# A change to a kernel

A Trainium2 kernel in raw Bass. Each change is traced through the code before it is run; then its result is given, and at the end why.

## The inputs

From the reference program:

~~~python
kernel_name = 'mk_prb_d1_jaxref_r4_49d362'
~~~

The reference program's inputs, by name, type and shape:

~~~text
L0_attn_x: float32 [4, 512, 512]
L0_attn_Win: float32 [2048, 512]
L0_attn_Wconv: float32 [1024, 1, 4]
L0_attn_bconv: float32 [1024]
L0_attn_Wx: float32 [160, 1024]
L0_attn_Wdt: float32 [1024, 128]
L0_attn_bdt: float32 [1024]
L0_attn_Wout: float32 [512, 1024]
L0_attn_A_log: float32 [1024, 16]
L0_attn_D: float32 [1024]
L0_ffn_w_gating: float32 [2, 512, 2048]
L0_ffn_w_linear: float32 [2048, 512]
~~~

## The kernel

This version passes the check below.

~~~python
from contextlib import ExitStack
import concourse.bass as bass
from concourse import mybir
F32 = mybir.dt.float32
BF16 = mybir.dt.bfloat16
FP8 = mybir.dt.float8e4
U8 = mybir.dt.uint8
ALU = mybir.AluOpType
ACT = mybir.ActivationFunctionType
P = 128
B, L, H = 4, 512, 512
DI, N, TAPS, R = 1024, 16, 4, 128
HID = 2048
T = B * L
HT = H // P
LT = L // P
KU = DI // P
EPS = 1e-5
FP8_MAX = 240.0
Z_CAP = 30.0
C_TAP, C_BCONV, C_BDT, C_D, NCOL = 0, 4, 5, 6, 7
CHUNK = 2048
CHUNKS = (2 * H // P * HID + HID // P * H) // CHUNK
CHUNKS_PER_B = CHUNKS // B
NS = 2
G = N // NS
SLOTS = 4
PRODS = 8
HIDS = (3, 3, 3, 3, 4)
FFN_UNITS, MOST = len(HIDS), max(HIDS)
LIN = {4: (), 5: (0,), 6: (1, 2), 7: (3,)}
LIN_COPIED = {(5, 15): (0,), (6, 12): (1,), (6, 15): (2,), (7, 15): (3,)}
LIN_ADDED = {(6, 2): (0,), (6, 15): (1,), (7, 9): (2,)}
def build(nc, x, xT, win_hs, win_gate, wdt, wx, cols, alog, wffn, wout, outT):
    dram = [nc.dram_tensor(name, shape, dt, kind="Internal").ap() for name, shape, dt in (
        ("xnT_d", [B, P, HT * L], F32), ("xn8_d", [B, P, HT * L], U8), ("unit_d", [B * KU, P, 3 * L], F32),
        ("bc_d", [B, 2 * N, L], F32), ("w8_d", [CHUNKS, P, CHUNK], U8))]
    with ExitStack() as both:
        ident = both.enter_context(nc.sbuf_tensor("ident", [P, P], F32))
        neg_a = both.enter_context(nc.sbuf_tensor("neg_a", [P, KU, N], F32))
        block_a(nc, x, win_hs, wx, wdt, cols, alog, wffn, ident, neg_a, dram)
        block_b(nc, xT, win_gate, wout, outT, ident, neg_a, dram)
def block_a(nc, x, win_hs, wx, wdt, cols, alog, wffn, ident, neg_a, dram):
    xnT_d, xn8_d, unit_d, bc_d, w8_d = dram
    with ExitStack() as ctx:
        def sb(name, shape, dt=F32):
            return ctx.enter_context(nc.sbuf_tensor(name, shape, dt))
        def ps(name, shape):
            return ctx.enter_context(nc.psum_tensor(name, shape, F32))
        def sem(name):
            return ctx.enter_context(nc.semaphore(name))
        x_all = sb("x_all", [P, B * LT, H])
        stats = sb("stats", [P, B * LT, 6])
        moments = sb("moments", [P, B * LT, 2])
        vare, sd, rstd, newton = (sb(n, [P, B * LT]) for n in ("vare", "sd", "rstd", "newton"))
        xn = sb("xn", [P, LT, H])
        xnT = sb("xnT", [P, HT, L])
        xn8 = sb("xn8", [P, HT * L], U8)
        cols_sb = sb("cols_sb", [P, KU, NCOL])
        win_sb = sb("win_sb", [P, KU, HT * P])
        wx_sb = sb("wx_sb", [P, KU, R + 2 * N])
        wdt_sb = sb("wdt_sb", [P, DI])
        conv = sb("conv", [P, 2, L])
        hs = sb("hs", [P, KU, L])
        hsd = sb("hsd", [P, 2, L])
        dtin = sb("dtin", [P, L])
        bc = sb("bc", [2 * N, L])
        soft = sb("soft", [P, 3, L])
        dt_du = sb("dt_du", [P, 2, 2, L])
        wf = sb("wf", [P, CHUNKS_PER_B, CHUNK])
        w8 = sb("w8", [P, CHUNKS_PER_B, CHUNK], U8)
        tp = [ps(f"tp{i}", [P, L]) for i in range(2)]
        proj = [ps(f"proj{i}", [P, L]) for i in range(3)]
        dt_ps = ps("dt_ps", [P, L])
        bc_ps = ps("bc_ps", [P, L])
        z_bank = [ps("z_ps", [P, L]), dt_ps, bc_ps]
        ident_zero, ident_ready = sem("ident_zero"), sem("ident_ready")
        const_loaded, alog_loaded, neg_a_ready = sem("const_loaded"), sem("alog_loaded"), sem("neg_a_ready")
        x_loaded, x_rest_loaded = sem("x_loaded"), sem("x_rest_loaded")
        var_ready, sd_ready = sem("var_ready"), sem("sd_ready")
        xn_ready, xn_used = sem("xn_ready"), sem("xn_used")
        tp_ready, xnT_ready, xnT_stored = sem("tp_ready"), sem("xnT_ready"), sem("xnT_stored")
        xn8_ready, xn8_stored = sem("xn8_ready"), sem("xn8_stored")
        wf_loaded = [sem(f"wf_loaded{i}") for i in range(CHUNKS_PER_B)]
        w8_ready = sem("w8_ready")
        w8_stored = [sem(f"w8_stored{i}") for i in range(CHUNKS_PER_B)]
        proj_ready, tap_ready, conv_ready, hs_ready = sem("proj_ready"), sem("tap_ready"), sem("conv_ready"), sem("hs_ready")
        hsd_ready, hsd_stored = sem("hsd_ready"), [sem(f"hsd_stored{i}") for i in range(2)]
        ssm_ready, ssm_copied, bc_stored = sem("ssm_ready"), sem("ssm_copied"), sem("bc_stored")
        dt_mm, z_ready, exp_done, soft_ready = sem("dt_mm"), sem("z_ready"), sem("exp_done"), sem("soft_ready")
        dt_ready, du_ready = sem("dt_ready"), sem("du_ready")
        dt_du_stored = [sem(f"dt_du_stored{i}") for i in range(2)]
        dve_done = sem("dve_done")
        waited = sem("waited")
        block = ctx.enter_context(nc.Block())
        def row(tensor, n):
            return tensor[bass.ds(n, 1), :, :].rearrange("o p n -> p (o n)")
        @block.sync
        def _(sp):
            def wait(semaphore, value):
                sp.wait_ge(semaphore, value)
                sp.sem_inc(waited, 1)
            for b in range(B):
                sp.dma_start(x_all[:, b * LT:(b + 1) * LT, :], x[b * L:(b + 1) * L, :].rearrange("(t p) h -> p t h", p=P)
                             ).then_inc(x_rest_loaded if b else x_loaded, 16)
                if b == 0:
                    sp.dma_start(win_sb[:, :, :], win_hs).then_inc(const_loaded, 16)
                    sp.dma_start(cols_sb[:, :, :], cols).then_inc(const_loaded, 16)
                    sp.dma_start(wx_sb[:, :, :], wx).then_inc(const_loaded, 16)
                    sp.dma_start(wdt_sb[:, :], wdt).then_inc(const_loaded, 16)
            sp.dma_start(neg_a[:, :, :], alog).then_inc(alog_loaded, 16)
            with sp.Fori(0, B) as b:
                for i in range(CHUNKS_PER_B):
                    wait(w8_ready, b * CHUNKS_PER_B + i + 1)
                    sp.dma_start(wf[:, i, :], row(wffn, b * CHUNKS_PER_B + i)).then_inc(wf_loaded[i], 16)
                wait(xnT_ready, b * HT + HT + 2)
                sp.dma_start(row(xnT_d, b), xnT[:, :, :].rearrange("p k l -> p (k l)")).then_inc(xnT_stored, 16)
                wait(xn8_ready, b + 2)
                sp.dma_start(row(xn8_d, b), xn8[:, :]).then_inc(xn8_stored, 16)
                for i in range(CHUNKS_PER_B):
                    wait(w8_ready, b * CHUNKS_PER_B + i + 1 + CHUNKS_PER_B)
                    sp.dma_start(row(w8_d, b * CHUNKS_PER_B + i), w8[:, i, :]).then_inc(w8_stored[i], 16)
                for k in range(KU):
                    wait(hsd_ready, b * KU + k + 2)
                    sp.dma_start(row(unit_d, b * KU + k)[:, 2 * L:3 * L], hsd[:, k % 2, :]).then_inc(hsd_stored[k % 2], 16)
                wait(ssm_copied, b + 1)
                sp.dma_start(row(bc_d, b), bc[:, :]).then_inc(bc_stored, 16)
                for k in range(KU):
                    wait(du_ready, b * KU + k + 1 + KU)
                    sp.dma_start(row(unit_d, b * KU + k)[:, 0:2 * L], dt_du[:, k % 2, :, :].rearrange("p w l -> p (w l)")
                                 ).then_inc(dt_du_stored[k % 2], 16)
            for stored in [xnT_stored, xn8_stored, bc_stored] + w8_stored:
                wait(stored, 16 * B + 16)
            for stored in hsd_stored + dt_du_stored:
                wait(stored, 16 * B * (KU // 2) + 16)
        @block.gpsimd
        def _(pool):
            nc.gpsimd.memset(ident[:, :], 0.0).then_inc(ident_zero, 1)
            pool.wait_ge(ident_zero, 1)
            nc.gpsimd.affine_select(out=ident[:, :], in_=ident[:, :], compare_op=ALU.not_equal, fill=1.0,
                                    base=0, pattern=[[-1, P]], channel_multiplier=1).then_inc(ident_ready, 1)
            with pool.Fori(0, B) as b:
                pool.wait_ge(xnT_ready, b * HT + HT + 2)
                pool.wait_ge(xn8_stored, b * 16 + 16)
                pool.sem_inc(waited, 1)
                nc.gpsimd.tensor_copy(xn8[:, :].bitcast(FP8), xnT[:, :, :].rearrange("p k l -> p (k l)"),
                                      saturate=False).then_inc(xn8_ready, 1)
                for k in range(KU):
                    pool.wait_ge(dt_ready, b * KU + k + 1 + KU)
                    nc.gpsimd.tensor_tensor(dt_du[:, k % 2, 1, :], dt_du[:, k % 2, 0, :], hs[:, k, :], ALU.mult).then_inc(du_ready, 1)
        @block.vector
        def _(dve):
            STATS_LINKS, CONV_LINKS = 6, 2
            links = [0]
            def link(ins, base=0):
                links[0] += 1
                ins.then_inc(dve_done, 1)
                dve.wait_ge(dve_done, base + links[0])
            def layernorm(first, last, n):
                for t in range(first, last):
                    ins = nc.vector.bn_stats(out=stats[:, t, :], in_=x_all[:, t, :])
                link(ins)
                for t in range(first, last):
                    ins = nc.vector.bn_aggr(out=moments[:, t, :], in_=stats[:, t, :])
                link(ins)
                var, dev, r, step = (a[:, first:last] for a in (vare, sd, rstd, newton))
                nc.vector.tensor_scalar(var, moments[:, first:last, 1], EPS, None, ALU.add).then_inc(var_ready, 1)
                dve.wait_ge(sd_ready, n)
                link(nc.vector.reciprocal(r, dev))
                link(nc.vector.tensor_tensor(step, r, r, ALU.mult))
                link(nc.vector.tensor_tensor(step, step, var, ALU.mult))
                link(nc.vector.tensor_scalar(step, step, -0.5, 1.5, ALU.mult, ALU.add))
                link(nc.vector.tensor_tensor(r, r, step, ALU.mult))
            def normalise(b):
                for t in range(LT):
                    tile = bass.ds(b * LT + t, 1)
                    ins = nc.vector.tensor_scalar(xn[:, t, :], x_all[:, tile, :].rearrange("p o h -> p (o h)"),
                                                  moments[:, tile, 0:1].rearrange("p o c -> p (o c)"), rstd[:, tile],
                                                  ALU.subtract, ALU.mult)
                ins.then_inc(xn_ready, 1)
            dve.sem_inc(w8_ready, CHUNKS_PER_B)
            dve.sem_inc(dt_ready, KU)
            dve.wait_ge(x_loaded, 16)
            layernorm(0, LT, 1)
            normalise(0)
            dve.wait_ge(x_rest_loaded, 16 * (B - 1))
            layernorm(LT, B * LT, 2)
            dve.wait_ge(neg_a_ready, 1)
            nc.vector.tensor_scalar(neg_a[:, :, :], neg_a[:, :, :], -1.0, None, ALU.mult).then_inc(neg_a_ready, 1)
            dve.wait_ge(const_loaded, 64)
            before = links[0]
            with dve.Fori(0, B) as b:
                links[0] = before
                for k in range(KU):
                    dve.wait_ge(tap_ready, b * KU + k + 1)
                    for back in range(1, TAPS):
                        ins = nc.vector.scalar_tensor_tensor(
                            out=conv[:, k % 2, back:L], in0=proj[k % 3][:, 0:L - back],
                            scalar=cols_sb[:, k, C_TAP + TAPS - 1 - back:C_TAP + TAPS - back],
                            in1=conv[:, k % 2, back:L], op0=ALU.mult, op1=ALU.add)
                        if back < TAPS - 1:
                            link(ins, b * (KU * CONV_LINKS))
                    ins.then_inc(conv_ready, 1)
                    if k == 1:
                        dve.wait_ge(xn_used, b + 1)
                        normalise((b + 1) % B)
                    if 2 <= k < 2 + CHUNKS_PER_B:
                        i = k - 2
                        dve.wait_ge(wf_loaded[i], b * 16 + 16)
                        dve.wait_ge(w8_stored[i], b * 16 + 16)
                        dve.sem_inc(waited, 1)
                        nc.vector.tensor_scalar(w8[:, i, :].bitcast(FP8), wf[:, i, :], FP8_MAX, -FP8_MAX,
                                                ALU.min, ALU.max, saturate=False).then_inc(w8_ready, 1)
                assert links[0] == before + KU * CONV_LINKS
                def capped(k):
                    dve.wait_ge(dt_mm, b * KU + k + 1)
                    if k >= 3:
                        dve.wait_ge(dt_ready, b * KU + k - 2 + KU)
                    nc.vector.tensor_scalar(soft[:, k % 3, :], z_bank[k % 3][:, :], cols_sb[:, k, C_BDT:C_BDT + 1], Z_CAP,
                                            ALU.add, ALU.min).then_inc(z_ready, 1)
                capped(0)
                capped(1)
                for k in range(KU):
                    dve.wait_ge(soft_ready, b * KU + k + 1)
                    dve.wait_ge(dt_du_stored[k % 2], b * (16 * KU // 2) + 16 * (k // 2) + 16)
                    nc.vector.scalar_tensor_tensor(
                        out=dt_du[:, k % 2, 0, :], in0=z_bank[k % 3][:, :], scalar=cols_sb[:, k, C_BDT:C_BDT + 1],
                        in1=soft[:, k % 3, :], op0=ALU.add, op1=ALU.max).then_inc(dt_ready, 1)
                    if k + 2 < KU:
                        capped(k + 2)
        @block.scalar
        def _(act):
            def copy_tiles(b, first, last):
                for h in range(first, last):
                    act.wait_ge(tp_ready, b * HT + h + 1)
                    if h == 0:
                        act.wait_ge(xnT_stored, b * 16 + 16)
                        act.wait_ge(xn8_ready, b + 1)
                    nc.scalar.activation(xnT[:, h, :], tp[h % 2][:, :], ACT.Copy).then_inc(xnT_ready, 1)
            act.sem_inc(xnT_ready, 2)
            act.sem_inc(xn8_ready, 1)
            act.sem_inc(du_ready, KU)
            act.sem_inc(hsd_ready, 1)
            act.wait_ge(var_ready, 1)
            nc.scalar.activation(sd[:, 0:LT], vare[:, 0:LT], ACT.Sqrt).then_inc(sd_ready, 1)
            copy_tiles(0, 0, HT)
            act.wait_ge(var_ready, 2)
            nc.scalar.activation(sd[:, LT:], vare[:, LT:], ACT.Sqrt).then_inc(sd_ready, 1)
            act.wait_ge(alog_loaded, 16)
            nc.scalar.activation(neg_a[:, :, :], neg_a[:, :, :], ACT.Exp).then_inc(neg_a_ready, 1)
            act.wait_ge(const_loaded, 64)
            with act.Fori(0, B) as b:
                def newest_tap(k):
                    act.wait_ge(proj_ready, b * KU + k + 1)
                    if k >= 2:
                        act.wait_ge(hs_ready, b * KU + k - 1)
                    nc.scalar.activation(conv[:, k % 2, :], proj[k % 3][:, :], ACT.Identity,
                                         bias=cols_sb[:, k, C_BCONV:C_BCONV + 1],
                                         scale=cols_sb[:, k, C_TAP + TAPS - 1:C_TAP + TAPS]).then_inc(tap_ready, 1)
                def silu(k):
                    act.wait_ge(conv_ready, b * KU + k + 1)
                    act.wait_ge(du_ready, b * KU + k + 1)
                    if k == 0:
                        act.wait_ge(hsd_ready, b * KU + 1)
                    nc.scalar.activation(hs[:, k, :], conv[:, k % 2, :], ACT.Silu).then_inc(hs_ready, 1)
                def skip_term(k):
                    act.wait_ge(hs_ready, b * KU + k + 1)
                    act.wait_ge(hsd_stored[k % 2], b * (16 * KU // 2) + 16 * (k // 2) + 16)
                    nc.scalar.activation(hsd[:, k % 2, :], hs[:, k, :], ACT.Copy,
                                         scale=cols_sb[:, k, C_D:C_D + 1]).then_inc(hsd_ready, 1)
                newest_tap(0)
                for k in range(1, KU):
                    newest_tap(k)
                    if k >= 2:
                        skip_term(k - 2)
                    silu(k - 1)
                copy_tiles(b + 1, 0, 2)
                skip_term(KU - 2)
                silu(KU - 1)
                copy_tiles(b + 1, 2, HT)
                skip_term(KU - 1)
                act.wait_ge(ssm_ready, b + 1)
                act.wait_ge(bc_stored, b * 16 + 16)
                nc.scalar.activation(dtin[:, :], dt_ps[:, :], ACT.Copy)
                nc.scalar.activation(bc[:, :], bc_ps[0:2 * N, :], ACT.Copy).then_inc(ssm_copied, 1)
                nc.scalar.preload_act_table_set("natural_log_exp_and_others")
                for k in range(KU):
                    act.wait_ge(z_ready, b * KU + k + 1)
                    nc.scalar.activation(soft[:, k % 3, :], soft[:, k % 3, :], ACT.Exp).then_inc(exp_done, 1)
                    act.wait_ge(exp_done, b * KU + k + 1)
                    nc.scalar.activation(soft[:, k % 3, :], soft[:, k % 3, :], ACT.Ln, bias=1.0).then_inc(soft_ready, 1)
        @block.tensor
        def _(pe):
            def transposes(b, first, last):
                for h in range(first, last):
                    if h == 0:
                        pe.wait_ge(xn_ready, b + 1)
                    pe.wait_ge(xnT_ready, b * HT + h + 1)
                    for t in range(LT):
                        ins = nc.tensor.transpose(tp[h % 2][:, t * P:(t + 1) * P], xn[:, t, h * P:(h + 1) * P], ident[:, :])
                    ins.then_inc(tp_ready, 1)
            for stored in [xnT_stored, xn8_stored, bc_stored] + w8_stored + hsd_stored + dt_du_stored:
                pe.sem_inc(stored, 16)
            pe.wait_ge(ident_ready, 1)
            transposes(0, 0, HT)
            pe.wait_ge(const_loaded, 64)
            with pe.Fori(0, B) as b:
                def project(k):
                    if k >= 3:
                        pe.wait_ge(conv_ready, b * KU + k - 2)
                    for h in range(HT):
                        ins = nc.tensor.matmul(proj[k % 3][:, :], win_sb[:, k, h * P:(h + 1) * P], xnT[:, h, :],
                                               start=(h == 0), stop=(h == HT - 1))
                        if k == 0 and h == 0:
                            ins.then_inc(xn_used, 1)
                    ins.then_inc(proj_ready, 1)
                def ssm_inputs(k):
                    pe.wait_ge(hs_ready, b * KU + k + 1)
                    if k == 0:
                        pe.wait_ge(dt_ready, b * KU + KU)
                    nc.tensor.matmul(dt_ps[:, :], wx_sb[:, k, 0:R], hs[:, k, :], start=(k == 0), stop=(k == KU - 1))
                    ins = nc.tensor.matmul(bc_ps[0:2 * N, :], wx_sb[:, k, R:R + 2 * N], hs[:, k, :],
                                           start=(k == 0), stop=(k == KU - 1))
                    if k == KU - 1:
                        ins.then_inc(ssm_ready, 1)
                pe.wait_ge(xnT_ready, b * HT + HT + 2)
                project(0)
                project(1)
                for k in range(2, KU):
                    project(k)
                    ssm_inputs(k - 2)
                transposes(b + 1, 0, 2)
                ssm_inputs(KU - 2)
                transposes(b + 1, 2, HT)
                ssm_inputs(KU - 1)
                pe.wait_ge(ssm_copied, b + 1)
                for k in range(KU):
                    if k >= 3:
                        pe.wait_ge(dt_ready, b * KU + k - 2 + KU)
                    nc.tensor.matmul(z_bank[k % 3][:, :], wdt_sb[:, k * P:(k + 1) * P], dtin[:, :],
                                     start=True, stop=True).then_inc(dt_mm, 1)
def pe_pieces(k):
    pieces = [[] for _ in range(N)]
    def group(first, name, h=0):
        for c in range(4):
            pieces[first + c].append((name, h, c))
    if k < FFN_UNITS:
        for i in range(2 * HIDS[k]):
            pieces[i].append(("ffn", i, 0))
    if k < HT:
        group(6 if k == HT - 1 else 10, "out_b", k)
        group(10 if k == HT - 1 else 6, "gate")
    else:
        group(8 if k == HT else 0, "gate")
        for n, h in enumerate(LIN[k]):
            group((6 if k == HT + 1 else 4) + 4 * n, "lin", h)
        group(8 if k == KU - 1 else 12, "out_a", k - HT)
    return pieces
def bank_plan():
    order = []
    for k in range(KU):
        order.append((k, "back", 0))
        for piece in sum(pe_pieces(k), []):
            if piece[2] == 0:
                order.append((k, piece[0], piece[1]))
    plan = {}
    for n, group in enumerate(order):
        twice = [(g, True, i) for i, g in enumerate(order)] + [(g, False, i) for i, g in enumerate(order[:n])]
        plan[group] = (n % 3, [(g, wrapped) for g, wrapped, i in reversed(twice) if i % 3 == n % 3][:3])
    return plan
def block_b(nc, xT, win_gate, wout, outT, ident, neg_a, dram):
    xnT_d, xn8_d, unit_d, bc_d, w8_d = dram
    plan = bank_plan()
    with ExitStack() as ctx:
        def sb(name, shape, dt=F32):
            return ctx.enter_context(nc.sbuf_tensor(name, shape, dt))
        def ps(name, shape):
            return ctx.enter_context(nc.psum_tensor(name, shape, F32))
        def sem(name):
            return ctx.enter_context(nc.semaphore(name))
        b_all = sb("b_all", [P, N, L])
        c_all = sb("c_all", [P, N, L])
        unit = sb("unit", [P, 2, 3, L])
        wgate = sb("wgate", [P, 2, HT * P])
        xnT = sb("xnT_b", [P, HT, L])
        xn8 = sb("xn8_b", [P, HT, L], U8)
        wout_sb = sb("wout_sb", [P, KU, H])
        wlin = sb("wlin", [P, HID // P, H], U8)
        wffn = sb("wffn", [P, 2, MOST, HT, 2, P], U8)
        y2 = sb("y2", [P, KU, L])
        sg = sb("sg", [P, 2, L])
        dbu = sb("dbu", [P, SLOTS, L])
        early = sb("early", [P, SLOTS, L])
        prod = sb("prod", [P, PRODS, L])
        gate_bf = sb("gate_bf", [P, MOST, L], BF16)
        up_bf = sb("up_bf", [P, MOST, L], BF16)
        act8 = sb("act8", [P, HID // P, L], U8)
        ffn_bf = sb("ffn_bf", [P, L], BF16)
        acc = sb("acc", [P, HT, L])
        y_t = sb("y_t", [P, L])
        da = [ps(f"da{i}", [P, L]) for i in range(SLOTS)]
        yT = ps("yT", [P, L])
        mm = [ps(f"mm{i}", [P, L]) for i in range(3)]
        const_loaded = sem("const_loaded_b")
        b_loaded = [sem(f"b_loaded{g}") for g in range(G)]
        c_loaded = [sem(f"c_loaded{g}") for g in range(G)]
        unit_loaded = [sem(f"unit_loaded{i}") for i in range(2)]
        wgate_loaded = [sem(f"wgate_loaded{i}") for i in range(2)]
        wffn_loaded = [sem(f"wffn_loaded{i}") for i in range(2)]
        xnT_loaded, xn8_loaded = sem("xnT_loaded"), sem("xn8_loaded")
        acc_loaded = [sem(f"acc_loaded{h}") for h in range(HT)]
        out_stored = [sem(f"out_stored{h}") for h in range(HT)]
        da_ready, dbu_ready, scanned = sem("da_ready"), sem("dbu_ready"), sem("scanned")
        prod_ready, prod_used = sem("prod_ready"), sem("prod_used")
        y_t_ready, back_mm, y2_ready = sem("y_t_ready"), sem("back_mm"), sem("y2_ready")
        gate_mm, sg_ready = sem("gate_mm"), sem("sg_ready")
        ffn_mm, ffn_copied, gelu_ready = sem("ffn_mm"), sem("ffn_copied"), sem("gelu_ready")
        act_bf_ready, act8_ready = sem("act_bf_ready"), sem("act8_ready")
        lin_mm, lin_copied, lin_added = sem("lin_mm"), sem("lin_copied"), sem("lin_added")
        out_a_mm, out_a_added = sem("out_a_mm"), sem("out_a_added")
        out_b_mm, out_b_added = sem("out_b_mm"), sem("out_b_added")
        waited = sem("waited_b")
        block = ctx.enter_context(nc.Block())
        def ffn_groups(b, k):
            return b * (2 * HID // P) + 2 * sum(HIDS[:k])
        def wffn_loads(b, k):
            return b * (16 * sum(HIDS[k % 2::2])) + 16 * sum(HIDS[k % 2:k + 1:2])
        def bank_read(b, k, name, at):
            if name == "ffn":
                return ffn_copied, ffn_groups(b, k) + at + 1
            if name == "gate":
                return sg_ready, b * KU + k + 1
            if name == "back":
                return y2_ready, b * KU + k
            if name == "out_b":
                return out_b_added, b * HT + k + 1
            return {"lin": lin_copied, "out_a": out_a_added}[name], b * HT + at + 1
        def unit_loads(b, k):
            return b * (16 * KU // 2) + 16 * (k // 2) + 16
        def run_units(eng, body):
            for k in range(HT):
                body(0, k, True)
            with eng.Fori(0, B - 1) as b:
                for k in range(HT, KU):
                    body(b, k, False)
                for k in range(HT):
                    body(b + 1, k, False)
            for k in range(HT, KU):
                body(B - 1, k, False)
        def row(tensor, n):
            return tensor[bass.ds(n, 1), :, :].rearrange("o p n -> p (o n)")
        @block.sync
        def _(sp):
            def wait(semaphore, value):
                sp.wait_ge(semaphore, value)
                sp.sem_inc(waited, 1)
            def load_unit(u, slot):
                sp.dma_start(unit[:, slot, :, :].rearrange("p w l -> p (w l)"), row(unit_d, u)).then_inc(unit_loaded[slot], 16)
            def load_wgate(k):
                sp.dma_start(wgate[:, k % 2, :], win_gate[k]).then_inc(wgate_loaded[k % 2], 16)
            def load_states(b, g, all_, first, loaded):
                src = bc_d[bass.ds(b, 1), first + g * NS:first + (g + 1) * NS, :].rearrange("o n l -> o (n l)")
                sp.dma_start(all_[:, g * NS:(g + 1) * NS, :].rearrange("p n l -> p (n l)"),
                             src.broadcast_to([P, NS * L])).then_inc(loaded[g], 16)
            def load_wffn(k):
                for j in range(HIDS[k]):
                    tile = sum(HIDS[:k]) + j
                    sp.dma_start(wffn[:, k % 2, j, :, :, :].rearrange("p h s c -> p (h s c)"),
                                 w8_d[tile // 2, :, tile % 2 * (CHUNK // 2):(tile % 2 + 1) * (CHUNK // 2)]).then_inc(wffn_loaded[k % 2], 16)
            def load_xnT(b):
                sp.dma_start(xnT[:, :, :].rearrange("p k l -> p (k l)"), row(xnT_d, b)).then_inc(xnT_loaded, 16)
            def load_xn8(b):
                sp.dma_start(xn8[:, :, :].rearrange("p k l -> p (k l)"), row(xn8_d, b)).then_inc(xn8_loaded, 16)
            def load_acc(b, h):
                sp.dma_start(acc[:, h, :], xT[h * P:(h + 1) * P, bass.ds(b * L, L)]).then_inc(acc_loaded[h], 16)
            def store_out(b, h):
                wait(out_b_added, b * HT + h + 1 + HT)
                sp.dma_start(outT[h * P:(h + 1) * P, bass.ds(b * L, L)], acc[:, h, :]).then_inc(out_stored[h], 16)
            load_unit(0, 0)
            load_states(0, 0, b_all, 0, b_loaded)
            load_states(0, 0, c_all, N, c_loaded)
            load_xn8(0)
            load_wffn(0)
            for g in range(1, G):
                load_states(0, g, b_all, 0, b_loaded)
                load_states(0, g, c_all, N, c_loaded)
                if g == 4:
                    load_wgate(0)
                    load_xnT(0)
            load_unit(1, 1)
            load_wgate(1)
            load_wffn(1)
            sp.dma_start(wlin[:, :, :].rearrange("p (c k) h -> p c (k h)", c=4),
                         w8_d[HID // P // 2:CHUNKS, :, :].rearrange("c p n -> p c n")).then_inc(const_loaded, 16)
            sp.dma_start(wout_sb[:, :, :], wout).then_inc(const_loaded, 16)
            for h in range(HT):
                load_acc(0, h)
            def loads(b, k, opening):
                u = b * KU + k
                last_batch = isinstance(b, int) and not opening
                if not (opening and k == 0) and not (last_batch and k == KU - 1):
                    wait(da_ready, u * N)
                    wait(dbu_ready, u * N)
                    wait(prod_used, u * N - N + 1 + PRODS)
                    load_unit(u + 1, (k + 1) % 2)
                    wait(gate_mm, u)
                    load_wgate((k + 1) % KU)
                if k < FFN_UNITS - 1 and not (opening and k == 0):
                    wait(ffn_mm, ffn_groups(b, k))
                    load_wffn(k + 1)
                if k == FFN_UNITS and not last_batch:
                    wait(ffn_mm, ffn_groups(b, k))
                    load_wffn(0)
                    load_xn8(b + 1)
                if k == KU - 1 and not last_batch:
                    for g in range(G):
                        wait(dbu_ready, u * N + (g + 1) * NS)
                        load_states(b + 1, g, b_all, 0, b_loaded)
                        wait(prod_ready, u * N + (g + 1) * NS)
                        load_states(b + 1, g, c_all, N, c_loaded)
                        if g == 4:
                            wait(gate_mm, u + 1)
                            load_xnT(b + 1)
            def outs(b, k):
                store_out(b - 1, k)
                wait(out_stored[k], b * 16)
                load_acc(b, k)
            for k in range(HT):
                loads(0, k, True)
            with sp.Fori(0, B - 1) as b:
                for k in range(HT, KU):
                    loads(b, k, False)
                for k in range(HT):
                    loads(b + 1, k, False)
                    if k >= 1:
                        outs(b + 1, k - 1)
                outs(b + 1, HT - 1)
            for k in range(HT, KU):
                loads(B - 1, k, False)
            for h in range(HT):
                store_out(B - 1, h)
            for h in range(HT):
                wait(out_stored[h], 16 * B)
        @block.scalar
        def _(act):
            def sum_of(u):
                act.wait_ge(prod_used, u * N + N + PRODS)
                nc.scalar.activation(y_t[:, :], yT[:, :], ACT.Copy).then_inc(y_t_ready, 1)
            def body(b, k, opening):
                u = b * KU + k
                before = (k - 1) % KU
                first = opening and k == 0
                for n in range(N):
                    if n == SLOTS and not first:
                        act.wait_ge(gate_mm, u)
                        nc.scalar.activation(sg[:, before % 2, :], mm[plan[(before, "gate", 0)][0]][:, :], ACT.Silu).then_inc(sg_ready, 1)
                        if before < FFN_UNITS:
                            act.wait_ge(ffn_copied, ffn_groups(b, k))
                            tiles = gate_bf[:, 0:HIDS[before], :]
                            nc.scalar.activation(tiles, tiles, ACT.Gelu_apprx_tanh).then_inc(gelu_ready, 1)
                        nc.scalar.preload_act_table_set("natural_log_exp_and_others")
                        sum_of(u - 1)
                    if n == 0:
                        act.wait_ge(unit_loaded[k % 2], unit_loads(b, k))
                    if n >= SLOTS:
                        act.wait_ge(prod_ready, u * N + n - SLOTS + 1)
                    elif not first:
                        act.wait_ge(scanned, u * N - N + n + 1)
                    nc.scalar.activation(da[n % SLOTS][:, :] if n >= SLOTS else early[:, n, :], unit[:, k % 2, 0, :], ACT.Exp,
                                         scale=neg_a[:, k, n:n + 1]).then_inc(da_ready, 1)
                    if k < FFN_UNITS and 0 <= n - 6 < 2 * HIDS[k]:
                        j, s = divmod(n - 6, 2)
                        if j == 0 and s == 0 and not first:
                            act.wait_ge(act8_ready, b * FFN_UNITS + k)
                        act.wait_ge(ffn_mm, ffn_groups(b, k) + n - 6 + 1)
                        nc.scalar.activation((gate_bf, up_bf)[s][:, j, :], mm[plan[(k, "ffn", n - 6)][0]][:, :],
                                             ACT.Copy).then_inc(ffn_copied, 1)
                    for h in LIN_COPIED.get((k, n), ()):
                        act.wait_ge(lin_mm, b * HT + h + 1)
                        act.wait_ge(lin_added, b * HT + h + 1)
                        nc.scalar.activation(ffn_bf[:, :], mm[plan[(k, "lin", h)][0]][:, :], ACT.Copy).then_inc(lin_copied, 1)
            nc.scalar.preload_act_table_set("natural_log_exp_and_others")
            run_units(act, body)
            act.wait_ge(gate_mm, B * KU)
            nc.scalar.activation(sg[:, (KU - 1) % 2, :], mm[plan[(KU - 1, "gate", 0)][0]][:, :], ACT.Silu).then_inc(sg_ready, 1)
            sum_of(B * KU - 1)
        @block.gpsimd
        def _(pool):
            def add_lin(b, h):
                pool.wait_ge(lin_copied, b * HT + h + 1)
                pool.wait_ge(out_a_added, b * HT + h + 1)
                nc.gpsimd.tensor_tensor(acc[:, h, :], acc[:, h, :], ffn_bf[:, :], ALU.add).then_inc(lin_added, 1)
            def body(b, k, opening):
                u = b * KU + k
                for n in range(N):
                    if n == 0:
                        pool.wait_ge(unit_loaded[k % 2], unit_loads(b, k))
                    if k == 0 and n % NS == 0:
                        pool.wait_ge(b_loaded[n // NS], b * 16 + 16)
                    if not (opening and k == 0 and n < SLOTS):
                        pool.wait_ge(scanned, u * N + n - SLOTS + 1)
                    nc.gpsimd.tensor_tensor(dbu[:, n % SLOTS, :], unit[:, k % 2, 1, :], b_all[:, n, :], ALU.mult).then_inc(dbu_ready, 1)
                    for h in LIN_ADDED.get((k, n), ()):
                        add_lin(b, h)
                    if n == 9 and k == 0 and not opening:
                        add_lin(b - 1, HT - 1)
            pool.sem_inc(lin_added, 1)
            run_units(pool, body)
            add_lin(B - 1, HT - 1)
        @block.vector
        def _(dve):
            def times_c(b, k, n):
                u = b * KU + k
                dve.wait_ge(scanned, u * N + n + 1)
                dve.wait_ge(prod_used, u * N + n + 1)
                if k == 0 and n % NS == 0:
                    dve.wait_ge(c_loaded[n // NS], b * 16 + 16)
                nc.vector.tensor_tensor(prod[:, n % PRODS, :], da[n % SLOTS][:, :], c_all[:, n, :], ALU.mult).then_inc(prod_ready, 1)
            def gated(u, k, bank):
                dve.wait_ge(back_mm, u + 1)
                dve.wait_ge(sg_ready, u + 1)
                nc.vector.tensor_tensor(y2[:, k, :], bank[:, :], sg[:, k % 2, :], ALU.mult).then_inc(y2_ready, 1)
            def add_first_half(b, h):
                dve.wait_ge(acc_loaded[h], b * 16 + 16)
                dve.wait_ge(out_a_mm, b * HT + h + 1)
                nc.vector.tensor_tensor(acc[:, h, :], mm[plan[(HT + h, "out_a", h)][0]][:, :], acc[:, h, :],
                                        ALU.add).then_inc(out_a_added, 1)
            def add_second_half(b, h, bank):
                dve.wait_ge(out_b_mm, b * HT + h + 1)
                dve.wait_ge(lin_added, b * HT + h + 2)
                nc.vector.tensor_tensor(acc[:, h, :], bank[:, :], acc[:, h, :], ALU.add).then_inc(out_b_added, 1)
            def body(b, k, opening):
                u = b * KU + k
                first = opening and k == 0
                for n in range(N):
                    dve.wait_ge(da_ready, u * N + n + 1)
                    dve.wait_ge(dbu_ready, u * N + n + 1)
                    if n < SLOTS and not first:
                        dve.wait_ge(prod_ready, u * N - SLOTS + n + 1)
                    nc.vector.tensor_tensor_scan(da[n % SLOTS][:, :], da[n % SLOTS][:, :] if n >= SLOTS else early[:, n, :], dbu[:, n % SLOTS, :], 0.0,
                                                 ALU.mult, ALU.add).then_inc(scanned, 1)
                    if n > 0:
                        times_c(b, k, n - 1)
                    elif k > 0:
                        times_c(b, k - 1, N - 1)
                    elif not opening:
                        times_c(b - 1, KU - 1, N - 1)
                    if n == 2 and 1 <= k < HT and not opening:
                        add_second_half(b - 1, k - 1, mm[plan[(k - 1, "out_b", k - 1)][0]])
                    if n == 4 and 1 <= k <= FFN_UNITS:
                        tiles = gate_bf[:, 0:HIDS[k - 1], :]
                        dve.wait_ge(gelu_ready, b * FFN_UNITS + k)
                        nc.vector.tensor_tensor(tiles, tiles, up_bf[:, 0:HIDS[k - 1], :], ALU.mult).then_inc(act_bf_ready, 1)
                    if n == 5 and 1 <= k <= FFN_UNITS:
                        dve.wait_ge(act_bf_ready, b * FFN_UNITS + k)
                        dve.sem_inc(waited, 1)
                        nc.vector.tensor_scalar(act8[:, sum(HIDS[:k - 1]):sum(HIDS[:k]), :].bitcast(FP8), gate_bf[:, 0:HIDS[k - 1], :],
                                                FP8_MAX, -FP8_MAX, ALU.min, ALU.max, saturate=False).then_inc(act8_ready, 1)
                    if n == 6 and not first:
                        gated(u - 1, (k - 1) % KU, mm[plan[(k, "back", 0)][0]])
                    if n == 3 and k > HT:
                        add_first_half(b, k - HT - 1)
                    if n == 3 and k == 0 and not opening:
                        add_first_half(b - 1, HT - 1)
                    if n == N - 1 and k == HT - 1 and not opening:
                        add_second_half(b - 1, k, mm[plan[(k, "out_b", k)][0]])
            run_units(dve, body)
            times_c(B - 1, KU - 1, N - 1)
            add_first_half(B - 1, HT - 1)
            gated(B * KU - 1, KU - 1, mm[0])
            for h in range(HT):
                add_second_half(B - 1, h, mm[(h + 1) % 3])
        @block.tensor
        def _(pe):
            def back(u, bank):
                pe.wait_ge(y_t_ready, u + 1)
                for t in range(LT):
                    ins = nc.tensor.transpose(bank[:, t * P:(t + 1) * P], y_t[:, t * P:(t + 1) * P], ident[:, :])
                ins.then_inc(back_mm, 1)
            def project_out(bank, h, c, first):
                return nc.tensor.matmul(bank[:, :], wout_sb[:, c, h * P:(h + 1) * P], y2[:, c, :],
                                        start=(c == first), stop=(c == first + KU // 2 - 1))
            def take_bank(b, k, group, opening):
                bank, befores = plan[(k,) + group]
                for (kb, name, at), wrapped in befores:
                    if not (opening and (wrapped or name == "out_b" or (name == "back" and kb == 0))):
                        pe.wait_ge(*bank_read(b - 1 if wrapped else b, kb, name, at))
                        if name != "out_b":
                            break
                return mm[bank]
            group_bank = [None]
            def beside(b, k, piece, opening):
                name, h, c = piece
                if name == "out_b" and opening:
                    return
                if name == "ffn":
                    j, s = divmod(h, 2)
                    if h == 0:
                        pe.wait_ge(wffn_loaded[k % 2], wffn_loads(b, k))
                        if k == 0:
                            pe.wait_ge(xn8_loaded, b * 16 + 16)
                    bank = take_bank(b, k, (name, h), opening)
                    pe.sem_inc(waited, 1)
                    for f in range(HT):
                        ins = nc.tensor.matmul(bank[:, :], wffn[:, k % 2, j, f, s, :].bitcast(FP8), xn8[:, f, :].bitcast(FP8),
                                               start=(f == 0), stop=(f == HT - 1))
                    ins.then_inc(ffn_mm, 1)
                    return
                if c == 0:
                    group_bank[0] = take_bank(b, k, (name, h), opening)
                bank = group_bank[0]
                if name == "gate":
                    if c == 0:
                        pe.wait_ge(wgate_loaded[k % 2], unit_loads(b, k))
                        if k == 0:
                            pe.wait_ge(xnT_loaded, b * 16 + 16)
                    ins = nc.tensor.matmul(bank[:, :], wgate[:, k % 2, c * P:(c + 1) * P], xnT[:, c, :],
                                           start=(c == 0), stop=(c == 3))
                    done = gate_mm
                elif name == "lin":
                    if c == 0:
                        pe.wait_ge(const_loaded, 32)
                        pe.wait_ge(act8_ready, b * FFN_UNITS + FFN_UNITS)
                        pe.sem_inc(waited, 1)
                    for i in range(4 * c, 4 * c + 4):
                        ins = nc.tensor.matmul(bank[:, :], wlin[:, i, h * P:(h + 1) * P].bitcast(FP8), act8[:, i, :].bitcast(FP8),
                                               start=(i == 0), stop=(i == HID // P - 1))
                    done = lin_mm
                elif name == "out_a":
                    if c == 0:
                        pe.wait_ge(const_loaded, 32)
                        pe.wait_ge(y2_ready, b * KU + KU // 2)
                    ins = project_out(bank, h, c, 0)
                    done = out_a_mm
                else:
                    if c == 0:
                        pe.wait_ge(y2_ready, b * KU)
                    ins = project_out(bank, h, KU // 2 + c, KU // 2)
                    done = out_b_mm
                if c == 3:
                    ins.then_inc(done, 1)
            def body(b, k, opening):
                u = b * KU + k
                first = opening and k == 0
                pe.wait_ge(unit_loaded[k % 2], unit_loads(b, k))
                if not first:
                    pe.wait_ge(y_t_ready, u)
                for t in range(LT):
                    nc.tensor.matmul(yT[:, t * P:(t + 1) * P], unit[:, k % 2, 2, t * P:(t + 1) * P], ident[:, :],
                                     start=(t == 0), stop=False, is_transpose=True, skip_group_check=True)
                if not first:
                    back(u - 1, take_bank(b, k, ("back", 0), opening))
                for n, pieces in enumerate(pe_pieces(k)):
                    pe.wait_ge(prod_ready, u * N + n + 1)
                    for t in range(LT):
                        ins = nc.tensor.matmul(yT[:, t * P:(t + 1) * P], prod[:, n % PRODS, t * P:(t + 1) * P], ident[:, :],
                                               start=False, stop=(n == N - 1), is_transpose=True, skip_group_check=True)
                    ins.then_inc(prod_used, 1)
                    for piece in pieces:
                        beside(b, k, piece, opening)
            pe.sem_inc(prod_used, PRODS)
            pe.sem_inc(out_b_added, HT)
            run_units(pe, body)
            pe.wait_ge(sg_ready, B * KU)
            pe.wait_ge(y2_ready, B * KU - 1)
            pe.wait_ge(lin_copied, B * HT)
            pe.wait_ge(out_a_added, B * HT)
            back(B * KU - 1, mm[0])
            for h in range(HT):
                if h == HT - 1:
                    pe.wait_ge(out_b_added, B * HT + 1)
                if h == 0:
                    pe.wait_ge(y2_ready, B * KU)
                for c in range(KU // 2, KU):
                    ins = project_out(mm[(h + 1) % 3], h, c, KU // 2)
                ins.then_inc(out_b_mm, 1)
def kernel(L0_attn_x, L0_attn_Win, L0_attn_Wconv, L0_attn_bconv, L0_attn_Wx, L0_attn_Wdt, L0_attn_bdt,
           L0_attn_Wout, L0_attn_A_log, L0_attn_D, L0_ffn_w_gating, L0_ffn_w_linear):
    import numpy as np
    import concourse.bacc as bacc
    from concourse.bass_utils import run_bass_kernel_spmd
    x = np.asarray(L0_attn_x).reshape(T, H)
    win = np.asarray(L0_attn_Win).reshape(2, KU, P, HT, P)
    win_hs = win[0].transpose(3, 0, 2, 1).reshape(P, KU, HT * P)
    win_gate = win[1].transpose(0, 3, 2, 1).reshape(KU, P, HT * P)
    wdt = np.asarray(L0_attn_Wdt).T
    wx = np.asarray(L0_attn_Wx).reshape(R + 2 * N, KU, P).transpose(2, 1, 0)
    columns = [np.asarray(L0_attn_Wconv).reshape(DI, TAPS)]
    columns += [np.asarray(a).reshape(DI, 1) for a in (L0_attn_bconv, L0_attn_bdt, L0_attn_D)]
    cols = np.concatenate(columns, 1).reshape(KU, P, NCOL).transpose(1, 0, 2)
    alog = np.asarray(L0_attn_A_log).reshape(KU, P, N).transpose(1, 0, 2)
    gating = np.asarray(L0_ffn_w_gating).reshape(2, HT, P, HID // P, P).transpose(3, 2, 1, 0, 4)
    gating = gating.reshape(HID // P // 2, 2, P, CHUNK // 2).transpose(0, 2, 1, 3).reshape(-1, P, CHUNK)
    linear = np.asarray(L0_ffn_w_linear).reshape(HID // P, P, H).transpose(1, 0, 2)
    linear = linear.reshape(P, -1, CHUNK).transpose(1, 0, 2)
    wout = np.asarray(L0_attn_Wout).reshape(H, KU, P).transpose(2, 1, 0)
    given = {
        "x": x, "xT": x.T, "win_hs": win_hs, "win_gate": win_gate, "wdt": wdt, "wx": wx,
        "cols": cols, "alog": alog, "wffn": np.concatenate([gating, linear], 0), "wout": wout,
    }
    nc = bacc.Bacc("TRN2", target_bir_lowering=False, num_devices=1)
    arrays = {f"in_{name}": np.ascontiguousarray(a) for name, a in given.items()}
    args = [nc.dram_tensor(name, a.shape, mybir.dt.from_np(a.dtype), kind="ExternalInput").ap() for name, a in arrays.items()]
    outT = nc.dram_tensor("out", (H, T), F32, kind="ExternalOutput").ap()
    build(nc, *args, outT)
    r = run_bass_kernel_spmd(nc, [arrays], core_ids=[0])
    return np.ascontiguousarray(r.results[0]["out"].T).reshape(B, L, H)
~~~

## The check

Each version is built for the chip and then run in the instruction-level simulator with its race detector on. The run must end, and the outputs must be finite and agree with the reference within bounds. A version can fail by a data race, a semaphore race, a deadlock, NaN or inf, wrong values, a read of memory that it has not written, or a refusal by the build. The simulator fills memory that was never written with NaN and refuses most reads of bytes that still belong to an earlier tile. The race detector takes semaphore waits and drains, with what follows from them, as order. Queue order serves between TensorE's matmuls and transposes, except in the row-tile case below; on another engine it does not order a compute instruction's write after an earlier compute instruction's read, whatever the distance. It also counts as data races, when nothing orders them, two engines on one PSUM bank and 32-partition quadrant, reads included; two matmuls from different row tiles of one tiling mode into one bank and quadrant; and two Pool instructions in which different Q7 cores both read or both write the same 16 partitions, the cores being counted from each operand's start partition. A wait on an engine's compute instruction covers its earlier compute instructions. Most reads of SBUF or PSUM bytes last written under another tensor's name are refused, padding included.

## Change 1, to the kernel above

~~~diff
--- before.py
+++ after.py
@@ -28,9 +28,13 @@
 PRODS = 8
 HIDS = (3, 3, 3, 3, 4)
 FFN_UNITS, MOST = len(HIDS), max(HIDS)
-LIN = {4: (), 5: (0,), 6: (1, 2), 7: (3,)}
-LIN_COPIED = {(5, 15): (0,), (6, 12): (1,), (6, 15): (2,), (7, 15): (3,)}
-LIN_ADDED = {(6, 2): (0,), (6, 15): (1,), (7, 9): (2,)}
+GATE = {4: 8, 5: 0, 6: 0, 7: 0}
+OUT_A = {4: 12, 5: 10, 6: 4, 7: 4}
+OUT_A_ADDED = {(5, 5): 0, (6, 5): 1, (6, 12): 2, (7, 12): 3}
+LIN = {4: (), 5: ((0, 6),), 6: ((1, 8), (2, 12)), 7: ((3, 8),)}
+LIN_MADE = {h: k for k in LIN for h, _ in LIN[k]}
+LIN_COPIED = {(5, 15): 0, (6, 15): 1, (7, 5): 2, (7, 15): 3}
+LIN_ADDED = {(6, 2): 0, (7, 2): 1, (7, 9): 2}
 def build(nc, x, xT, win_hs, win_gate, wdt, wx, cols, alog, wffn, wout, outT):
     dram = [nc.dram_tensor(name, shape, dt, kind="Internal").ap() for name, shape, dt in (
         ("xnT_d", [B, P, HT * L], F32), ("xn8_d", [B, P, HT * L], U8), ("unit_d", [B * KU, P, 3 * L], F32),
@@ -340,29 +344,29 @@
                     nc.tensor.matmul(z_bank[k % 3][:, :], wdt_sb[:, k * P:(k + 1) * P], dtin[:, :],
                                      start=True, stop=True).then_inc(dt_mm, 1)
 def pe_pieces(k):
-    pieces = [[] for _ in range(N)]
-    def group(first, name, h=0):
+    pieces = [[] for _ in range(1 + N)]
+    def group(after, name, h=0):
         for c in range(4):
-            pieces[first + c].append((name, h, c))
+            pieces[1 + after + c].append((name, h, c))
     if k < FFN_UNITS:
         for i in range(2 * HIDS[k]):
             pieces[i].append(("ffn", i, 0))
     if k < HT:
-        group(6 if k == HT - 1 else 10, "out_b", k)
-        group(10 if k == HT - 1 else 6, "gate")
+        group(6, "gate")
+        group(8 if k == HT - 1 else 10, "out_b", k)
     else:
-        group(8 if k == HT else 0, "gate")
-        for n, h in enumerate(LIN[k]):
-            group((6 if k == HT + 1 else 4) + 4 * n, "lin", h)
-        group(8 if k == KU - 1 else 12, "out_a", k - HT)
+        group(GATE[k], "gate")
+        for h, after in LIN[k]:
+            group(after, "lin", h)
+        group(OUT_A[k], "out_a", k - HT)
     return pieces
 def bank_plan():
     order = []
     for k in range(KU):
-        order.append((k, "back", 0))
-        for piece in sum(pe_pieces(k), []):
-            if piece[2] == 0:
-                order.append((k, piece[0], piece[1]))
+        for n, pieces in enumerate(pe_pieces(k)):
+            if n == 1:
+                order.append((k, "back", 0))
+            order += [(k, name, h) for name, h, c in pieces if c == 0]
     plan = {}
     for n, group in enumerate(order):
         twice = [(g, True, i) for i, g in enumerate(order)] + [(g, False, i) for i, g in enumerate(order[:n])]
@@ -575,10 +579,11 @@
                         act.wait_ge(ffn_mm, ffn_groups(b, k) + n - 6 + 1)
                         nc.scalar.activation((gate_bf, up_bf)[s][:, j, :], mm[plan[(k, "ffn", n - 6)][0]][:, :],
                                              ACT.Copy).then_inc(ffn_copied, 1)
-                    for h in LIN_COPIED.get((k, n), ()):
+                    if (k, n) in LIN_COPIED:
+                        h = LIN_COPIED[k, n]
                         act.wait_ge(lin_mm, b * HT + h + 1)
                         act.wait_ge(lin_added, b * HT + h + 1)
-                        nc.scalar.activation(ffn_bf[:, :], mm[plan[(k, "lin", h)][0]][:, :], ACT.Copy).then_inc(lin_copied, 1)
+                        nc.scalar.activation(ffn_bf[:, :], mm[plan[(LIN_MADE[h], "lin", h)][0]][:, :], ACT.Copy).then_inc(lin_copied, 1)
             nc.scalar.preload_act_table_set("natural_log_exp_and_others")
             run_units(act, body)
             act.wait_ge(gate_mm, B * KU)
@@ -600,8 +605,8 @@
                     if not (opening and k == 0 and n < SLOTS):
                         pool.wait_ge(scanned, u * N + n - SLOTS + 1)
                     nc.gpsimd.tensor_tensor(dbu[:, n % SLOTS, :], unit[:, k % 2, 1, :], b_all[:, n, :], ALU.mult).then_inc(dbu_ready, 1)
-                    for h in LIN_ADDED.get((k, n), ()):
-                        add_lin(b, h)
+                    if (k, n) in LIN_ADDED:
+                        add_lin(b, LIN_ADDED[k, n])
                     if n == 9 and k == 0 and not opening:
                         add_lin(b - 1, HT - 1)
             pool.sem_inc(lin_added, 1)
@@ -645,8 +650,21 @@
                         times_c(b, k - 1, N - 1)
                     elif not opening:
                         times_c(b - 1, KU - 1, N - 1)
-                    if n == 2 and 1 <= k < HT and not opening:
+                    if n == 3 and 1 <= k < HT and not opening:
                         add_second_half(b - 1, k - 1, mm[plan[(k - 1, "out_b", k - 1)][0]])
+                    if n == 4 and 1 <= k <= FFN_UNITS:
+                        tiles = gate_bf[:, 0:HIDS[k - 1], :]
+                        dve.wait_ge(gelu_ready, b * FFN_UNITS + k)
+                        nc.vector.tensor_tensor(tiles, tiles, up_bf[:, 0:HIDS[k - 1], :], ALU.mult).then_inc(act_bf_ready, 1)
+                    if n == 5 and 1 <= k <= FFN_UNITS:
+                        dve.wait_ge(act_bf_ready, b * FFN_UNITS + k)
+                        dve.sem_inc(waited, 1)
+                        nc.vector.tensor_scalar(act8[:, sum(HIDS[:k - 1]):sum(HIDS[:k]), :].bitcast(FP8), gate_bf[:, 0:HIDS[k - 1], :],
+                                                FP8_MAX, -FP8_MAX, ALU.min, ALU.max, saturate=False).then_inc(act8_ready, 1)
+                    if n == 6 and not first:
+                        gated(u - 1, (k - 1) % KU, mm[plan[(k, "back", 0)][0]])
+                    if (k, n) in OUT_A_ADDED:
+                        add_first_half(b, OUT_A_ADDED[k, n])
                     if n == 4 and 1 <= k <= FFN_UNITS:
                         tiles = gate_bf[:, 0:HIDS[k - 1], :]
                         dve.wait_ge(gelu_ready, b * FFN_UNITS + k)
@@ -666,7 +684,6 @@
                         add_second_half(b - 1, k, mm[plan[(k, "out_b", k)][0]])
             run_units(dve, body)
             times_c(B - 1, KU - 1, N - 1)
-            add_first_half(B - 1, HT - 1)
             gated(B * KU - 1, KU - 1, mm[0])
             for h in range(HT):
                 add_second_half(B - 1, h, mm[(h + 1) % 3])
@@ -688,7 +705,7 @@
                         if name != "out_b":
                             break
                 return mm[bank]
-            group_bank = [None]
+            group_bank = {}
             def beside(b, k, piece, opening):
                 name, h, c = piece
                 if name == "out_b" and opening:
@@ -707,8 +724,8 @@
                     ins.then_inc(ffn_mm, 1)
                     return
                 if c == 0:
-                    group_bank[0] = take_bank(b, k, (name, h), opening)
-                bank = group_bank[0]
+                    group_bank[name] = take_bank(b, k, (name, h), opening)
+                bank = group_bank[name]
                 if name == "gate":
                     if c == 0:
                         pe.wait_ge(wgate_loaded[k % 2], unit_loads(b, k))
@@ -742,6 +759,9 @@
             def body(b, k, opening):
                 u = b * KU + k
                 first = opening and k == 0
+                before, *after = pe_pieces(k)
+                for piece in before:
+                    beside(b, k, piece, opening)
                 pe.wait_ge(unit_loaded[k % 2], unit_loads(b, k))
                 if not first:
                     pe.wait_ge(y_t_ready, u)
@@ -750,7 +770,7 @@
                                      start=(t == 0), stop=False, is_transpose=True, skip_group_check=True)
                 if not first:
                     back(u - 1, take_bank(b, k, ("back", 0), opening))
-                for n, pieces in enumerate(pe_pieces(k)):
+                for n, pieces in enumerate(after):
                     pe.wait_ge(prod_ready, u * N + n + 1)
                     for t in range(LT):
                         ins = nc.tensor.matmul(yT[:, t * P:(t + 1) * P], prod[:, n % PRODS, t * P:(t + 1) * P], ident[:, :],
~~~

### Trace

1. Hunks in order.
- Constants: `GATE`, `OUT_A`, `OUT_A_ADDED`, `LIN_MADE` are new; `LIN`, `LIN_COPIED`, `LIN_ADDED` change shape.
- `pe_pieces`: 17 lists instead of 16, with list 0 issued before the unit's first product. The positions of gate, lin, out_a and out_b move, and with them banks `mm0..2`.
- `bank_plan`: "back" now comes at list 1.
- Scalar body: one lin copy per (k, n), bank taken from `LIN_MADE`.
- Pool body: one `add_lin` per (k, n).
- Vector body: `add_second_half` moves from n == 2 to n == 3. Blocks for n == 4, n == 5, n == 6 and `OUT_A_ADDED` are inserted. Buffers: `gate_bf`, `up_bf`, `act8`, `y2`, `acc`. Semaphores: `act_bf_ready`, `act8_ready`, `y2_ready`, `out_a_added`.
- Vector tail: the last `add_first_half(B - 1, HT - 1)` goes.
- Tensor: `group_bank` becomes a dict, `before` pieces are issued at the top of the body, and the loop runs over `after`.

2. Do the list indices stay in bounds? The largest `after` is 12 (`OUT_A[4]` and nothing above it), and 1 + 12 + 3 = 16, the last index of 17 lists. The ffn pieces use lists 0..7 at most. The order holds 8 back + 32 ffn + 8 gate + 4 out_b + 4 lin + 4 out_a = 60 groups, a multiple of 3, so the bank cycle wraps cleanly. `plan[(HT + h, "out_a", h)]` and `plan[(LIN_MADE[h], "lin", h)]` are both keys that exist. Tracing the Python raises no key error.

3. Does unit 0 (opening, k = 0) run? Its order is ffn0 (bank 0), back (1), ffn1 (2), ffn2 (0), ffn3 (1), ffn4 (2), ffn5 (0), gate (1), out_b (2). `before` holds ffn0, and `take_bank` skips the wrapped predecessors. `wffn_loaded[0]` and `xn8_loaded` are waited for, since `h == 0` is in this piece. ffn2, in the n = 1 list, waits `ffn_copied >= 1`. The scalar engine copies ffn0 at n = 6 after `prod_ready >= 3`. The vector engine reaches 3 products without the PE, because `prod_used` starts at 8. ffn4 waits for 2 copies (scalar n = 7) and ffn5 for 3 (n = 8, `prod_ready >= 5`). Gate starts in the n = 6 list, waits for 4 copies (n = 9, `prod_ready >= 6`), and the PE has released 7 products by then. No cycle.

4. Does unit 1 reach n = 4 on the vector engine? PE `before` is ffn0 of unit 1 on index 9, bank 0, whose predecessor is ffn5: `ffn_copied >= 6`, met at scalar n = 11 of unit 0. The scalar engine at n = 4 waits `gate_mm >= 1`, makes `sg`, waits `ffn_copied >= 6`, runs Gelu on `gate_bf[:, 0:3, :]` and increments `gelu_ready` to 1. `sum_of(0)` waits `prod_used >= 24`, which the 16 releases of unit 0 plus 8 meet. Back (index 10, bank 1) waits `sg_ready >= 1`. Then `da_ready` reaches 21 and vector n = 4 proceeds. This point is reached.

5. Did the insertion replace the old blocks or join them? The vector hunk has only `+` lines for n == 4, 5, 6, and its trailing context begins with the old `if n == 4 and 1 <= k <= FFN_UNITS:`. The old n == 5, `gated` and both `n == 3` `add_first_half` lines are between hunks and stay. So each block now exists twice.

6. At unit 1, n = 4 the vector queue therefore holds, with `links` or waits between them as follows:
`nc.vector.tensor_tensor(tiles, tiles, up_bf[...], ALU.mult).then_inc(act_bf_ready, 1)`
`dve.wait_ge(gelu_ready, b * FFN_UNITS + k)`
`nc.vector.tensor_tensor(tiles, tiles, up_bf[...], ALU.mult).then_inc(act_bf_ready, 1)`.
Does the second wait order the pair? `gelu_ready >= 1` was already true before the first product, and it is incremented by the scalar engine alone, so it says nothing about the first multiply. The wait on `act_bf_ready` comes only at n = 5. The second multiply reads `gate_bf` bytes that the first writes, and writes bytes that the first reads. The Trainium skill's Vector page states that the DRAIN does not make a same-engine read-after-write safe without a semaphore, and the check does not accept queue order for a write after an earlier read. The pair is unordered: a data race, on every schedule.

7. Do n = 5 and n = 6 add more? At n = 5 the two `tensor_scalar` writes of `act8[:, 0:3, :]` both follow `act_bf_ready >= 1`. With two increments per unit, that wait covers only the first multiply, so the conversion may also read `gate_bf` under the second. At n = 6 `gated` runs twice: equal values into `y2`, but `y2_ready` rises by 2 per unit and no longer means what `bank_read` and the out projections expect. `act8_ready` doubles as well, so the lin group's wait for 5 is met after about three units.

8. Values: apart from the order, `gate_bf` becomes gelu * up * up, which is wrong. `add_first_half(0, 0)` runs at (5, 3) and again at (5, 5), adding the bank twice into `acc`, and `out_a_added` grows too fast. These come later than step 6.

9. Remaining places. Moving `add_second_half` to n == 3 keeps its waits on `out_b_mm` and `lin_added`. `group_bank` keyed by name separates gate from out_b, which overlap at k = HT - 1 (lists 7..10 against 9..12). Lin pieces of h = 1 and h = 2 in unit 6 occupy lists 9..12 and 13..16, so one key suffices. The removed tail call leaves (7, 12) to make the last half, which would be right if the old in-loop calls were gone.

10. Ranking: the unordered pair on `gate_bf` at unit 1, n = 4 is met first and needs no particular timing. Premature counts on `act8_ready` and `y2_ready` and the wrong products follow. With the race detector on, the forecast is a data race. A build refusal has no support, and steps 3 and 4 show no hang before that point.

Verdict before the run: it fails with a data race (chance of passing: 2 in 100).

### Result

The version failed with a data race.

~~~text
RaceCondition: Single-core race (core 0)
READ(gate_bf) without proper synchronization with prior op WRITE(gate_bf) which is DVE instruction #279, but this READ is only synchronized with DVE instructions through #275.
Prior Instruction I-3879 : DVE TensorTensor wait:S[gelu_ready]>=1 out=[dt.bfloat16@gate_bf_set:[[2048, 128], [1, 1536]]] in=[dt.bfloat16@gate_bf_set:[[2048, 128], [1, 1536]], dt.bfloat16@up_bf_set:[[2048, 128], [1, 1536]]] op=AluOpType.mult  update:S[act_bf_ready]++1
Current Instruction I-3881 : DVE TensorTensor wait:S[gelu_ready]>=1 out=[dt.bfloat16@gate_bf_set:[[2048, 128], [1, 1536]]] in=[dt.bfloat16@gate_bf_set:[[2048, 128], [1, 1536]], dt.bfloat16@up_bf_set:[[2048, 128], [1, 1536]]] op=AluOpType.mult  update:S[act_bf_ready]++1
~~~

## Why change 1 failed

Another version passed the same check. Against the failing version:

~~~diff
--- before.py
+++ after.py
@@ -665,21 +665,6 @@
                         gated(u - 1, (k - 1) % KU, mm[plan[(k, "back", 0)][0]])
                     if (k, n) in OUT_A_ADDED:
                         add_first_half(b, OUT_A_ADDED[k, n])
-                    if n == 4 and 1 <= k <= FFN_UNITS:
-                        tiles = gate_bf[:, 0:HIDS[k - 1], :]
-                        dve.wait_ge(gelu_ready, b * FFN_UNITS + k)
-                        nc.vector.tensor_tensor(tiles, tiles, up_bf[:, 0:HIDS[k - 1], :], ALU.mult).then_inc(act_bf_ready, 1)
-                    if n == 5 and 1 <= k <= FFN_UNITS:
-                        dve.wait_ge(act_bf_ready, b * FFN_UNITS + k)
-                        dve.sem_inc(waited, 1)
-                        nc.vector.tensor_scalar(act8[:, sum(HIDS[:k - 1]):sum(HIDS[:k]), :].bitcast(FP8), gate_bf[:, 0:HIDS[k - 1], :],
-                                                FP8_MAX, -FP8_MAX, ALU.min, ALU.max, saturate=False).then_inc(act8_ready, 1)
-                    if n == 6 and not first:
-                        gated(u - 1, (k - 1) % KU, mm[plan[(k, "back", 0)][0]])
-                    if n == 3 and k > HT:
-                        add_first_half(b, k - HT - 1)
-                    if n == 3 and k == 0 and not opening:
-                        add_first_half(b - 1, HT - 1)
                     if n == N - 1 and k == HT - 1 and not opening:
                         add_second_half(b - 1, k, mm[plan[(k, "out_b", k)][0]])
             run_units(dve, body)
~~~

Change 1 inserts new `n == 4`, `n == 5`, `n == 6` and `OUT_A_ADDED` blocks in the vector `body` but leaves the old blocks standing below them. At k = 1, n = 4 the vector queue therefore holds two copies of `nc.vector.tensor_tensor(tiles, tiles, up_bf[...], ALU.mult).then_inc(act_bf_ready, 1)`. Both wait only for `gelu_ready`, which the scalar engine alone raises. It is already 1 when the first copy starts, so it says nothing about that copy's write. The message names this pair, I-3879 and I-3881, both waiting on `S[gelu_ready]>=1`: the second reads `gate_bf` while its order reaches only DVE instruction #275, and the write is #279.

The deciding rule is the check's, and the Vector page supports it: on the vector engine a same-engine read-after-write needs a semaphore wait or an explicit drain, because the DRAIN after every op is no data-visibility fence.

The repair deletes the old blocks, including both old `add_first_half` calls. That is a cure: one multiply per unit remains, and the `n == 5` conversion waits for it through `act_bf_ready`. In the kernel before change 1 the multiply stood once, which protected it.

A chip would give wrong values, because even in order the result is gelu * up * up. Whether it would also read stale bytes is open: the page measured stale reads of a `[P,1]` scalar operand and of the tail of a tile just written, not of a whole tile streamed again from its start. Not run on a chip.

The trace in hindsight. Steps 5 and 6 decided it: the old blocks stay, and `gelu_ready` cannot order the two multiplies. One false step. Step 6 says the queue holds the pair "with `links` or waits between them"; `links` exists only in `block_a`, and the one thing between them is the wait on `gelu_ready`. Step 7's early counts and step 8's squared factor and double add follow from the same duplicates. No run shows them separately, and the passing version has none of them. Its pass also settles in the simulator the doubts of steps 2, 3, 4 and 9 on banks, list positions and the removed tail call.

To carry over. When a change inserts blocks that repeat lines already in a loop body, check that the old copies are deleted. If both stay, ask whether any wait of the second copy counts the first copy's own completion.
